# A change to a kernel

A Trainium2 kernel in Tile for eight cores. Each change is traced through the code before it is run; then its result is given, and at the end why.

## The inputs

From the reference program:

~~~python
kernel_name = 'mk_xattn_ffn_d2_seqx_r8_2cc354'
~~~

The reference program's inputs, by name, type and shape, before any split over the cores:

~~~text
x: bfloat16 [2, 512, 128]
ctx_1024: bfloat16 [2, 77, 128]
L0_xattn_Wq: bfloat16 [128, 128]
L0_xattn_bq: bfloat16 [128]
L0_xattn_Wk: bfloat16 [128, 128]
L0_xattn_bk: bfloat16 [128]
L0_xattn_Wv: bfloat16 [128, 128]
L0_xattn_bv: bfloat16 [128]
L0_xattn_scale: bfloat16 [1, 1, 128]
L0_ffn_Wr: bfloat16 [8, 128]
L0_ffn_W1: bfloat16 [8, 512, 128]
L0_ffn_W2: bfloat16 [8, 128, 256]
L1_xattn_Wq: bfloat16 [128, 128]
L1_xattn_Wkv: bfloat16 [128, 256]
L1_ffn_W1: bfloat16 [512, 128]
L1_ffn_b1: bfloat16 [512]
L1_ffn_W2: bfloat16 [128, 512]
L1_ffn_b2: bfloat16 [128]
~~~

## The kernel

This version passes the check below.

~~~python
from concourse import bass, masks, mybir
F32 = mybir.dt.float32
BF = mybir.dt.bfloat16
ACT = mybir.ActivationFunctionType
ALU = mybir.AluOpType
AX = mybir.AxisListType
ENG = mybir.EngineType
J = 77
def input_shard_spec():
    return {
        "x": ("core_a", ("core_b", "hbm"), None),
        "ctx_1024": ("core_a", None, None),
    }
def kernel(tc, ins, outs):
    nc = tc.nc
    V, S, PE, G_, SP = nc.vector, nc.scalar, nc.tensor, nc.gpsimd, nc.sync
    out = outs[0]
    PSUM = bass.MemoryType.PSUM
    with (
        tc.tile_pool(name="sb", bufs=1) as sb,
        tc.tile_pool(name="ps", bufs=2, space=PSUM) as ps,
        tc.manual_schedule(engines={ENG.PE, ENG.DVE, ENG.Activation, ENG.Pool, ENG.SP}),
    ):
        def T(shape, dt=BF, name=None):
            return sb.tile(list(shape), dt, name=name)
        def P(tag, shape=(128, 512), dt=F32):
            return ps.tile(list(shape), dt, name="p_" + tag, tag=tag)
        def cols(name, k):
            return T([128, k], F32, name=name)
        ctx, x = T([128, 128], name="ctx"), T([128, 128], name="x")
        wk, wq, wv = (T([128, 128], name=n) for n in ("wk", "wq", "wv"))
        sc, bkc, bqc = (T([128, 1], name=n) for n in ("sc", "bkc", "bqc"))
        bvr = T([1, 128], name="bvr")
        b1r, b2r = T([1, 512], name="b1r"), T([1, 128], name="b2r")
        wr = T([8, 128], name="wr")
        w1 = [T([128, 16, 128], name=f"w1_{g}") for g in range(2)]
        w2 = T([128, 8, 256], name="w2")
        lq, lkv = T([128, 128], name="lq"), T([128, 256], name="lkv")
        f1, f2 = T([128, 4, 128], name="f1"), T([128, 512], name="f2")
        W1 = ins["L0_ffn_W1"]
        SP.dma_start(out=ctx[:J], in_=ins["ctx_1024"][0])
        S.dma_start(out=wk[:], in_=ins["L0_xattn_Wk"][:])
        SP.dma_start(out=x[:], in_=ins["x"][0])
        S.dma_start(out=sc[:], in_=ins["L0_xattn_scale"][0].rearrange("a d -> d a"))
        SP.dma_start(out=wv[:], in_=ins["L0_xattn_Wv"][:])
        S.dma_start(out=wq[:], in_=ins["L0_xattn_Wq"][:])
        for g in (1, 0):
            SP.dma_start(out=w1[g][:],
                         in_=W1[:, g * 256:(g + 1) * 256, :].rearrange("e (q t) c -> e q (t c)", t=16))
        SP.dma_start(out=w2[:], in_=ins["L0_ffn_W2"][:].rearrange("e c f -> c e f"))
        SP.dma_start(out=lq[:], in_=ins["L1_xattn_Wq"][:])
        SP.dma_start(out=lkv[:], in_=ins["L1_xattn_Wkv"][:])
        SP.dma_start(out=f1[:], in_=ins["L1_ffn_W1"][:].rearrange("(p t) c -> p t c", t=4))
        SP.dma_start(out=f2[:], in_=ins["L1_ffn_W2"][:])
        S.preload_act_table_set("natural_log_exp_and_others")
        ident = T([128, 128], name="ident")
        masks.make_identity(nc, ident[:])
        G_.dma_start(out=bkc[:], in_=ins["L0_xattn_bk"][:].unsqueeze(1))
        G_.dma_start(out=bqc[:], in_=ins["L0_xattn_bq"][:].unsqueeze(1))
        G_.dma_start(out=bvr[:], in_=ins["L0_xattn_bv"][:].unsqueeze(0))
        hm = T([128, 144], F32, name="hm")
        onesr = T([1, 128], name="onesr")
        onesf = T([128, 128], F32, name="onesf")
        epsc = cols("epsc", 1)
        vaug = T([128, 144], name="vaug")
        V.memset(epsc[:], 1e-5)
        V.memset(onesr[:], 1.0)
        V.memset(hm[:], 1.0)
        V.memset(vaug[:J, 128:144], 1.0)
        V.memset(onesf[:], 1.0)
        for ap, pat in ((hm[:, 0:128], [[8, 16], [0, 8]]), (hm[:, 128:144], [[8, 16]])):
            G_.affine_select(out=ap, in_=ap, pattern=[[-s, n] for s, n in pat],
                             compare_op=ALU.is_ge, fill=0.0, base=0, channel_multiplier=1)
            G_.affine_select(out=ap, in_=ap, pattern=pat,
                             compare_op=ALU.is_ge, fill=0.0, base=7, channel_multiplier=-1)
        G_.dma_start(out=wr[:], in_=ins["L0_ffn_Wr"][:])
        identf = T([128, 128], F32, name="identf")
        G_.tensor_copy(out=identf[:], in_=ident[:])
        cm = T([128, 128], name="cm")
        G_.tensor_scalar(out=cm[:], in0=ident[:], scalar1=1.0 / 128, scalar2=None, op0=ALU.subtract)
        G_.dma_start(out=b1r[:], in_=ins["L1_ffn_b1"][:].unsqueeze(0))
        G_.dma_start(out=b2r[:], in_=ins["L1_ffn_b2"][:].unsqueeze(0))
        def rstd(xin, name):
            st, ag, rs = cols("st" + name, 6), cols("ag" + name, 2), cols("rs" + name, 2)
            V.bn_stats(out=st[:], in_=xin)
            V.bn_aggr(out=ag[:], in_=st[:])
            S.activation(out=rs[:, 0:1], in_=ag[:, 1:2], func=ACT.Ln, bias=epsc[:])
            S.activation(out=rs[:, 1:2], in_=rs[:, 0:1], func=ACT.Exp, scale=-0.5)
            return ag[:, 0:1], rs[:, 1:2]
        def norm(xin, m, rs, name):
            xn = T([128, 128], name="xn" + name)
            V.tensor_scalar(out=xn[:], in0=xin, scalar1=m, scalar2=rs, op0=ALU.subtract, op1=ALU.mult)
            pt = P("c", (128, 128), BF)
            PE.transpose(pt[:], xn[:], ident[:])
            xt = T([128, 128], name="xt" + name)
            V.tensor_copy(out=xt[:], in_=pt[:])
            return xt
        pc = P("c", (128, J), BF)
        PE.transpose(pc[:], ctx[:J], ident[:J, :J])
        ctxT = T([128, J], name="ctxT")
        V.tensor_copy(out=ctxT[:], in_=pc[:])
        pk = P("g", (128, J))
        PE.matmul(pk[:], lhsT=wk[:], rhs=ctxT[:], start=True, stop=True)
        spc = cols("spc", 6)
        S.activation(out=spc[:, 0:1], in_=sc[:], func=ACT.Abs)
        S.activation(out=spc[:, 1:2], in_=spc[:, 0:1], func=ACT.Exp, scale=-1.0)
        S.activation(out=spc[:, 2:3], in_=spc[:, 1:2], func=ACT.Ln, bias=1.0)
        mA, rA = rstd(x[:], "a")
        bc = cols("bc", 2)
        V.tensor_scalar(out=bc[:, 0:1], in0=bkc[:], scalar1=1e-6, scalar2=None, op0=ALU.add)
        k1, k2, k3, k6 = (T([128, J], name=n) for n in ("k1", "k2", "k3", "k6"))
        V.tensor_scalar(out=k1[:], in0=pk[:], scalar1=bc[:, 0:1], scalar2=1e-6, op0=ALU.add, op1=ALU.max)
        V.scalar_tensor_tensor(out=spc[:, 3:4], in0=sc[:], scalar=0.0, in1=spc[:, 2:3], op0=ALU.max, op1=ALU.add)
        V.tensor_tensor(out=k2[:], in0=k1[:], in1=k1[:], op=ALU.mult)
        V.tensor_tensor(out=k3[:], in0=k2[:], in1=k1[:], op=ALU.mult)
        S.activation(out=spc[:, 4:5], in_=spc[:, 3:4], func=ACT.Ln)
        r26 = T([128, 2], name="r26")
        rq = T([128, 1], name="rq")
        r6 = cols("r6", 1)
        S.activation(out=r26[:, 0:1], in_=spc[:, 4:5], func=ACT.Exp, scale=-2.0)
        S.activation(out=r26[:, 1:2], in_=spc[:, 4:5], func=ACT.Exp, scale=-6.0)
        S.activation(out=k6[:], in_=k3[:], func=ACT.Square)
        S.activation(out=r6[:], in_=spc[:, 4:5], func=ACT.Exp, scale=-6.0)
        pv = P("v", (128, 128))
        PE.matmul(pv[:J], lhsT=onesr[:, :J], rhs=bvr[:], start=True, stop=False)
        PE.matmul(pv[:J], lhsT=ctxT[:], rhs=wv[:], start=False, stop=True)
        pw = P("w", (128, 128), BF)
        PE.transpose(pw[:J], k3[:], ident[:])
        pab = P("c", (128, 2))
        PE.matmul(pab[:J, 0:1], lhsT=k2[:], rhs=r26[:, 0:1], start=True, stop=True)
        PE.matmul(pab[:J, 1:2], lhsT=k6[:], rhs=r26[:, 1:2], start=True, stop=True)
        xt = norm(x[:], mA, rA, "a")
        S.copy(out=vaug[:J, 0:128], in_=pv[:J])
        lnk = cols("lnk", 4)
        S.activation(out=lnk[:J, 0:2], in_=pab[:J], func=ACT.Ln)
        S.activation(out=lnk[:J, 2:3], in_=lnk[:J, 1:2], func=ACT.Exp, scale=-0.5)
        S.activation(out=lnk[:J, 3:4], in_=lnk[:J, 0:1], func=ACT.Exp, scale=0.5)
        k3T = T([128, 128], name="k3T")
        S.copy(out=k3T[:J], in_=pw[:J])
        pq = P("v", (128, 128))
        PE.matmul(pq[:], lhsT=wq[:], rhs=xt[:], start=True, stop=True)
        V.tensor_scalar(out=bc[:, 1:2], in0=bqc[:], scalar1=1e-6, scalar2=None, op0=ALU.add)
        V.tensor_scalar(out=rq[:], in0=r26[:, 0:1], scalar1=1e12, scalar2=None, op0=ALU.mult)
        vs = T([128, 144], name="vs")
        V.tensor_scalar(out=vs[:J], in0=vaug[:J], scalar1=lnk[:J, 2:3], scalar2=lnk[:J, 3:4], op0=ALU.mult, op1=ALU.mult)
        pkv = P("g", (128, 144))
        PE.matmul(pkv[:], lhsT=k3T[:J], rhs=vs[:J], start=True, stop=True)
        q1, q2, q3, q6 = (T([128, 128], name=n) for n in ("q1", "q2", "q3", "q6"))
        V.tensor_scalar(out=q1[:], in0=pq[:], scalar1=bc[:, 1:2], scalar2=1e-6, op0=ALU.add, op1=ALU.max)
        V.tensor_tensor(out=q2[:], in0=q1[:], in1=q1[:], op=ALU.mult)
        V.tensor_tensor(out=q3[:], in0=q2[:], in1=q1[:], op=ALU.mult)
        S.activation(out=q6[:], in_=q3[:], func=ACT.Square)
        kvb = T([128, 144], name="kvb")
        V.scalar_tensor_tensor(out=kvb[:], in0=pkv[:], scalar=r6[:], in1=hm[:], op0=ALU.mult, op1=ALU.mult)
        pabq = P("c", (128, 2))
        PE.matmul(pabq[:, 0:1], lhsT=q2[:], rhs=rq[:], start=True, stop=True)
        PE.matmul(pabq[:, 1:2], lhsT=q6[:], rhs=r26[:, 1:2], start=True, stop=True)
        pn = P("c", (128, 144))
        PE.matmul(pn[:], lhsT=q3[:], rhs=kvb[:], start=True, stop=True)
        lnq = cols("lnq", 4)
        S.activation(out=lnq[:, 0:2], in_=pabq[:], func=ACT.Ln)
        S.activation(out=lnq[:, 2:3], in_=lnq[:, 1:2], func=ACT.Exp, scale=0.5)
        S.activation(out=lnq[:, 3:4], in_=lnq[:, 0:1], func=ACT.Exp, scale=-0.5)
        w1t = [T([128, 16, 128], name=f"w1t_{g}") for g in range(2)]
        w2t = T([128, 16, 128], name="w2t")
        w2v = w2[:].rearrange("c e (q t) -> c (e q) t", t=16)
        def prep(dst, src, k, eng):
            p = P("w", (128, 4, 128), BF)
            for t in range(4):
                PE.transpose(p[:, t, :], src(4 * k + t), ident[:])
            d = dst[:, 4 * k:4 * k + 4, :]
            if eng is S:
                S.copy(out=d, in_=p[:])
            else:
                eng.tensor_copy(out=d, in_=p[:])
        def prep_g(k, eng):
            prep(w1t[1], lambda t: w1[1][:, t, :], k, eng)
        def prep_v(k, eng):
            prep(w1t[0], lambda t: w1[0][:, t, :], k, eng)
        def prep_2(k, eng):
            prep(w2t, lambda t: w2v[:, :, t], k, eng)
        wrs = T([8, 4], F32, name="wrs")
        V.tensor_reduce(out=wrs[:, 0:1], in_=wr[:], axis=AX.X, op=ALU.add)
        V.tensor_scalar(out=wrs[:, 1:2], in0=wrs[:, 0:1], scalar1=1.0 / 128, scalar2=None, op0=ALU.mult)
        wrc = T([8, 128], F32, name="wrc")
        V.tensor_scalar(out=wrc[:], in0=wr[:], scalar1=wrs[:, 1:2], scalar2=None, op0=ALU.subtract)
        pw = P("w", (128, 8))
        PE.transpose(pw[:], wrc[:], identf[:8, :8])
        wrt = cols("wrt", 8)
        S.copy(out=wrt[:], in_=pw[:])
        prep_g(0, S)
        den = cols("den", 16)
        V.scalar_tensor_tensor(out=den[:], in0=lnq[:, 2:3].to_broadcast([128, 16]), scalar=lnq[:, 3:4],
                               in1=pn[:, 128:144], op0=ALU.mult, op1=ALU.add)
        rden = T([128, 16, 1], F32, name="rden")
        V.reciprocal(out=rden[:, :, 0], in_=den[:])
        at = T([128, 16, 8], F32, name="at")
        V.tensor_tensor(out=at[:], in0=pn[:, 0:128].rearrange("p (h d) -> p h d", d=8),
                        in1=rden[:].to_broadcast([128, 16, 8]), op=ALU.mult)
        x1 = T([128, 128], F32, name="x1")
        V.tensor_tensor(out=x1[:], in0=at[:].rearrange("p h d -> p (h d)"), in1=x[:], op=ALU.add)
        prep_g(1, S)
        px = P("g", (128, 128))
        PE.transpose(px[:], x1[:], identf[:])
        mB, rB = rstd(x1[:], "b")
        x1t = T([128, 128], F32, name="x1t")
        S.copy(out=x1t[:], in_=px[:])
        S.preload_act_table_set("silu_and_others")
        prep_g(2, S)
        xt = norm(x1[:], mB, rB, "b")
        plg = P("c", (128, 8))
        PE.matmul(plg[:], lhsT=x1t[:], rhs=wrt[:], start=True, stop=True)
        mx, rt = cols("mx", 8), cols("rt", 4)
        hr = cols("hr", 1)
        V.tensor_scalar(out=hr[:], in0=rB, scalar1=0.5, scalar2=None, op0=ALU.mult)
        V.max(out=mx[:], in_=plg[:])
        V.tensor_scalar(out=rt[:, 0:1], in0=mx[:, 0:1], scalar1=mx[:, 1:2], scalar2=hr[:], op0=ALU.subtract, op1=ALU.mult)
        prep_g(3, S)
        S.activation(out=rt[:, 1:2], in_=rt[:, 0:1], func=ACT.Tanh)
        ra, rb = T([128, 8, 1], F32, name="ra"), T([128, 8, 1], F32, name="rb")
        V.tensor_scalar(out=ra[:, :, 0], in0=plg[:], scalar1=mx[:, 1:2], scalar2=0.5, op0=ALU.is_ge, op1=ALU.mult)
        V.scalar_tensor_tensor(out=rb[:, :, 0], in0=plg[:], scalar=mx[:, 0:1], in1=ra[:, :, 0], op0=ALU.is_ge, op1=ALU.subtract)
        prep_v(0, V)
        rw = T([128, 8, 16], BF, name="rw")
        V.scalar_tensor_tensor(out=rw[:], in0=rb[:].to_broadcast([128, 8, 16]), scalar=rt[:, 1:2],
                               in1=ra[:].to_broadcast([128, 8, 16]), op0=ALU.mult, op1=ALU.add)
        prw = P("c", (128, 128))
        PE.matmul(prw[:], lhsT=rw[:].rearrange("p e q -> p (e q)"), rhs=ident[:], start=True, stop=True)
        rwb = T([128, 1, 128], BF, name="rwb")
        pgs, pvs = [], []
        def gate(k):
            pg = P("g", (128, 4, 128))
            for t in range(4):
                PE.matmul(pg[:, t, :], lhsT=w1t[1][:, 4 * k + t, :], rhs=xt[:], start=True, stop=True)
            s = T([128, 4, 128], name=f"silu{k}")
            S.activation(out=s[:], in_=pg[:], func=ACT.Silu)
            return s
        def val(k):
            p = P("v", (128, 4, 128))
            for t in range(4):
                PE.matmul(p[:, t, :], lhsT=w1t[0][:, 4 * k + t, :], rhs=xt[:], start=True, stop=True)
            return p
        po = P("c", (128, 128))
        def down(k, a):
            for t in range(4):
                PE.matmul(po[:], lhsT=a[:, t, :], rhs=w2t[:, 4 * k + t, :], start=(k + t == 0), stop=(k + t == 6))
        def prod(k, s, p):
            a = T([128, 4, 128], name=f"sv{k}")
            V.tensor_tensor(out=a[:], in0=p[:], in1=s[:], op=ALU.mult)
            return a
        def weigh(k, a):
            b = T([128, 4, 128], name=f"act{k}")
            V.tensor_tensor(out=b[:], in0=a[:], in1=rwb[:].to_broadcast([128, 4, 128]), op=ALU.mult)
            return b
        s0 = gate(0)
        p0 = val(0)
        prep_v(1, V)
        prep_v(2, S)
        s1 = gate(1)
        p1 = val(1)
        a0 = prod(0, s0, p0)
        V.tensor_copy(out=rwb[:, 0, :], in_=prw[:])
        prep_v(3, S)
        s2 = gate(2)
        prep_2(0, S)
        a1 = prod(1, s1, p1)
        b0 = weigh(0, a0)
        p2 = val(2)
        s3 = gate(3)
        b1 = weigh(1, a1)
        prep_2(1, S)
        prep_2(2, S)
        p3 = val(3)
        a2 = prod(2, s2, p2)
        down(0, b0)
        down(1, b1)
        b2 = weigh(2, a2)
        prep_2(3, S)
        S.preload_act_table_set("natural_log_exp_and_others")
        a3 = prod(3, s3, p3)
        down(2, b2)
        b3 = weigh(3, a3)
        down(3, b3)
        x2b = T([128, 128], name="x2b")
        x2 = T([128, 128], F32, name="x2")
        pl = P("w", (128, 128))
        PE.matmul(pl[:], lhsT=lq[:], rhs=cm[:], start=True, stop=True)
        lqT = T([128, 128], name="lqT")
        S.copy(out=lqT[:], in_=pl[:])
        pl = P("w", (128, J))
        PE.matmul(pl[:], lhsT=lkv[:, 0:128], rhs=ctxT[:], start=True, stop=True)
        lk = T([128, J], name="lk")
        S.copy(out=lk[:], in_=pl[:])
        pl = P("w", (128, J))
        PE.matmul(pl[:], lhsT=lqT[:], rhs=lk[:], start=True, stop=True)
        G = T([128, J], name="G")
        S.mul(out=G[:], in_=pl[:], mul=float(128 ** -0.5))
        pl = P("v", (128, 128))
        PE.matmul(pl[:J], lhsT=ctxT[:], rhs=lkv[:, 128:256], start=True, stop=True)
        lv1 = T([128, 128], name="lv1")
        S.copy(out=lv1[:J], in_=pl[:J])
        fsrc = (f1[:].rearrange("p t c -> p (t c)"), f2[:])
        fs = cols("fs", 6)
        qa = [T([128, 512], name=f"qa{i}") for i in range(2)]
        qb = [T([128, 512], name=f"qb{i}") for i in range(2)]
        qt = [T([128, 4, 128], name=f"qt{i}") for i in range(2)]
        for i in range(2):
            S.activation(out=qa[i][:], in_=fsrc[i], func=ACT.Abs, accum_out=fs[:, i:i + 1])
        pm = P("g", (128, 2))
        PE.matmul(pm[:], lhsT=onesf[:], rhs=fs[:, 0:2], start=True, stop=True)
        V.tensor_tensor(out=x2b[:], in0=po[:], in1=x1[:], op=ALU.add)
        pt = P("c", (128, 128), BF)
        PE.transpose(pt[:], x2b[:], ident[:])
        V.tensor_tensor(out=x2[:], in0=po[:], in1=x1[:], op=ALU.add)
        x2T = T([128, 128], name="x2T")
        S.copy(out=x2T[:], in_=pt[:])
        mC, rC = rstd(x2[:], "c")
        pS = P("c", (128, J))
        PE.matmul(pS[:], lhsT=x2T[:], rhs=G[:], start=True, stop=True)
        sm = cols("sm", 4)
        V.tensor_reduce(out=sm[:, 0:1], in_=pS[:], axis=AX.X, op=ALU.max, negate=True)
        V.tensor_tensor(out=sm[:, 3:4], in0=sm[:, 0:1], in1=rC, op=ALU.mult)
        pr = T([128, J], name="pr")
        S.activation(out=pr[:], in_=pS[:], func=ACT.Exp, bias=sm[:, 3:4], scale=rC, accum_out=sm[:, 1:2])
        V.tensor_scalar(out=fs[:, 2:4], in0=pm[:], scalar1=1.0 / 65536, scalar2=1e-8, op0=ALU.mult, op1=ALU.max)
        V.reciprocal(out=fs[:, 4:6], in_=fs[:, 2:4])
        for i in range(2):
            G_.tensor_scalar(out=qa[i][:], in0=fsrc[i], scalar1=fs[:, 4 + i:5 + i], scalar2=192.0, op0=ALU.mult, op1=ALU.add)
            G_.tensor_scalar(out=qb[i][:], in0=qa[i][:], scalar1=193.0, scalar2=191.0, op0=ALU.min, op1=ALU.max)
        pT = P("c", (128, 128), BF)
        PE.transpose(pT[:J], pr[:], ident[:])
        prT = T([128, 128], name="prT")
        V.tensor_copy(out=prT[:J], in_=pT[:J])
        V.reciprocal(out=sm[:, 2:3], in_=sm[:, 1:2])
        pO = P("c", (128, 128))
        PE.matmul(pO[:], lhsT=prT[:J], rhs=lv1[:J], start=True, stop=True)
        pF = P("v", (128, 128))
        PE.matmul(pF[:], lhsT=onesr[:], rhs=b2r[:], start=True, stop=False)
        b1v = b1r[:].rearrange("a (p t) -> a p t", t=4)
        ph = [P("g", (128, 2, 128)) for _ in range(2)]
        for t in range(4):
            PE.matmul(ph[t // 2][:, t % 2, :], lhsT=b1v[:, :, t], rhs=onesr[:], start=(t % 2 == 0), stop=False)
        x3 = T([128, 128], F32, name="x3")
        V.scalar_tensor_tensor(out=x3[:], in0=pO[:], scalar=sm[:, 2:3], in1=x2[:], op0=ALU.mult, op1=ALU.add)
        mD, rD = rstd(x3[:], "d")
        S.preload_act_table_set("gelu_and_others")
        for i in range(2):
            p = P("w", (128, 4, 128), BF)
            for t in range(4):
                src = qb[i][:, t * 128:(t + 1) * 128] if i == 0 else qb[i][:].rearrange("c (p t) -> c p t", t=4)[:, :, t]
                PE.transpose(p[:, t, :], src, ident[:])
            V.tensor_scalar(out=qt[i][:], in0=p[:], scalar1=192.0, scalar2=None, op0=ALU.subtract)
        xt = norm(x3[:], mD, rD, "d")
        hs = []
        for k in range(2):
            for t in (2 * k, 2 * k + 1):
                PE.matmul(ph[k][:, t % 2, :], lhsT=qt[0][:, t, :], rhs=xt[:], start=False, stop=(t % 2 == 1))
            h = T([128, 2, 128], name=f"h{k}")
            S.activation(out=h[:], in_=ph[k][:], func=ACT.Gelu)
            hs.append(h)
        for k in range(2):
            for t in range(2):
                PE.matmul(pF[:], lhsT=hs[k][:, t, :], rhs=qt[1][:, 2 * k + t, :], start=False, stop=(k + t == 2))
        mine = T([128, 128], name="mine")
        V.tensor_tensor(out=mine[:], in0=pF[:], in1=x3[:], op=ALU.add)
        every = T([128, 8, 128], name="every")
        with tc.collective(replica_groups=[list(range(8))], shared_outs=[every[:]], sems=1) as cc:
            (recv,) = cc.sems
            cc.remote_dma_broadcast_einops(every[:], mine[:], remote_sem=recv, repeat="R p f -> S p R f")
            cc.wait_inc(recv, 16, acquire=[every[:]])
        SP.dma_start(out=out[:, :, :].flatten_outer_dims().rearrange("(r p) d -> p r d", p=128), in_=every[:])
~~~

## The check

Each version is built for the chip and then run in the instruction-level simulator with its race detector on. The run must end, and the outputs must be finite and agree with the reference within bounds. A version can fail by a data race, a semaphore race, a deadlock, NaN or inf, wrong values, a read of memory that it has not written, or a refusal by the build. The simulator fills memory that was never written with NaN and refuses most reads of bytes that still belong to an earlier tile. Tile gives a tile its slot at its first write; tiles of one tag take their slots in the order in which the code first writes them, while other ready work may be reordered; a deadlock over slots is found when the kernel is built.

## Change 1, to the kernel above

~~~diff
--- before.py
+++ after.py
@@ -38,60 +38,80 @@
         lq, lkv = T([128, 128], name="lq"), T([128, 256], name="lkv")
         f1, f2 = T([128, 4, 128], name="f1"), T([128, 512], name="f2")
         W1 = ins["L0_ffn_W1"]
-        SP.dma_start(out=ctx[:J], in_=ins["ctx_1024"][0])
-        S.dma_start(out=wk[:], in_=ins["L0_xattn_Wk"][:])
-        SP.dma_start(out=x[:], in_=ins["x"][0])
-        S.dma_start(out=sc[:], in_=ins["L0_xattn_scale"][0].rearrange("a d -> d a"))
-        SP.dma_start(out=wv[:], in_=ins["L0_xattn_Wv"][:])
-        S.dma_start(out=wq[:], in_=ins["L0_xattn_Wq"][:])
-        for g in (1, 0):
-            SP.dma_start(out=w1[g][:],
-                         in_=W1[:, g * 256:(g + 1) * 256, :].rearrange("e (q t) c -> e q (t c)", t=16))
-        SP.dma_start(out=w2[:], in_=ins["L0_ffn_W2"][:].rearrange("e c f -> c e f"))
-        SP.dma_start(out=lq[:], in_=ins["L1_xattn_Wq"][:])
-        SP.dma_start(out=lkv[:], in_=ins["L1_xattn_Wkv"][:])
-        SP.dma_start(out=f1[:], in_=ins["L1_ffn_W1"][:].rearrange("(p t) c -> p t c", t=4))
-        SP.dma_start(out=f2[:], in_=ins["L1_ffn_W2"][:])
+        loads = (
+            (ctx[:J], ins["ctx_1024"][0]),
+            (sc[:], ins["L0_xattn_scale"][0].rearrange("a d -> d a")),
+            (wk[:], ins["L0_xattn_Wk"][:]),
+            (x[:], ins["x"][0]),
+            (wv[:], ins["L0_xattn_Wv"][:]),
+            (wq[:], ins["L0_xattn_Wq"][:]),
+            (w1[1][:], W1[:, 256:512, :].rearrange("e (q t) c -> e q (t c)", t=16)),
+            (w1[0][:], W1[:, 0:256, :].rearrange("e (q t) c -> e q (t c)", t=16)),
+            (w2[:], ins["L0_ffn_W2"][:].rearrange("e c f -> c e f")),
+            (lq[:], ins["L1_xattn_Wq"][:]),
+            (lkv[:], ins["L1_xattn_Wkv"][:]),
+            (f1[:], ins["L1_ffn_W1"][:].rearrange("(p t) c -> p t c", t=4)),
+            (f2[:], ins["L1_ffn_W2"][:]),
+        )
+        for o, i in loads:
+            SP.dma_start(out=o, in_=i)
         S.preload_act_table_set("natural_log_exp_and_others")
         ident = T([128, 128], name="ident")
-        masks.make_identity(nc, ident[:])
-        G_.dma_start(out=bkc[:], in_=ins["L0_xattn_bk"][:].unsqueeze(1))
-        G_.dma_start(out=bqc[:], in_=ins["L0_xattn_bq"][:].unsqueeze(1))
-        G_.dma_start(out=bvr[:], in_=ins["L0_xattn_bv"][:].unsqueeze(0))
+        identf = T([128, 128], F32, name="identf")
         hm = T([128, 144], F32, name="hm")
         onesr = T([1, 128], name="onesr")
         onesf = T([128, 128], F32, name="onesf")
-        epsc = cols("epsc", 1)
+        onesc = T([128, 1], name="onesc")
         vaug = T([128, 144], name="vaug")
-        V.memset(epsc[:], 1e-5)
+        stats = {n: cols("st" + n, 12) for n in "abcd"}
+        pw_half = cols("pw_half", 2)
+        nhalf = pw_half[:, 0:1]
+        V.memset(ident[:], 1.0)
+        V.memset(identf[:], 1.0)
+        V.memset(hm[:], 1.0)
+        for n in "abcd":
+            V.memset(stats[n][:, 6:12], 0.0)
+            V.memset(stats[n][:, 8:9], 128 * 1e-5)
+        V.memset(pw_half[:, 0:1], -0.5)
+        V.memset(pw_half[:, 1:2], 0.5)
         V.memset(onesr[:], 1.0)
-        V.memset(hm[:], 1.0)
+        V.memset(onesc[:], 1.0)
         V.memset(vaug[:J, 128:144], 1.0)
         V.memset(onesf[:], 1.0)
+        G_.dma_start(out=bkc[:], in_=ins["L0_xattn_bk"][:].unsqueeze(1))
+        G_.affine_select(out=ident[:], in_=ident[:], pattern=[[-1, 128]], compare_op=ALU.is_equal, fill=0.0,
+                         base=0, channel_multiplier=1)
+        G_.dma_start(out=wr[:], in_=ins["L0_ffn_Wr"][:])
+        G_.dma_start(out=bvr[:], in_=ins["L0_xattn_bv"][:].unsqueeze(0))
+        G_.dma_start(out=bqc[:], in_=ins["L0_xattn_bq"][:].unsqueeze(1))
         for ap, pat in ((hm[:, 0:128], [[8, 16], [0, 8]]), (hm[:, 128:144], [[8, 16]])):
             G_.affine_select(out=ap, in_=ap, pattern=[[-s, n] for s, n in pat],
                              compare_op=ALU.is_ge, fill=0.0, base=0, channel_multiplier=1)
             G_.affine_select(out=ap, in_=ap, pattern=pat,
                              compare_op=ALU.is_ge, fill=0.0, base=7, channel_multiplier=-1)
-        G_.dma_start(out=wr[:], in_=ins["L0_ffn_Wr"][:])
-        identf = T([128, 128], F32, name="identf")
-        G_.tensor_copy(out=identf[:], in_=ident[:])
-        cm = T([128, 128], name="cm")
-        G_.tensor_scalar(out=cm[:], in0=ident[:], scalar1=1.0 / 128, scalar2=None, op0=ALU.subtract)
-        G_.dma_start(out=b1r[:], in_=ins["L1_ffn_b1"][:].unsqueeze(0))
-        G_.dma_start(out=b2r[:], in_=ins["L1_ffn_b2"][:].unsqueeze(0))
-        def rstd(xin, name):
-            st, ag, rs = cols("st" + name, 6), cols("ag" + name, 2), cols("rs" + name, 2)
-            V.bn_stats(out=st[:], in_=xin)
+        G_.affine_select(out=identf[:], in_=identf[:], pattern=[[-1, 128]], compare_op=ALU.is_equal, fill=0.0,
+                         base=0, channel_multiplier=1)
+        def moments(xin, name):
+            st, ag = stats[name], cols("ag" + name, 2)
+            V.bn_stats(out=st[:, 0:6], in_=xin)
             V.bn_aggr(out=ag[:], in_=st[:])
-            S.activation(out=rs[:, 0:1], in_=ag[:, 1:2], func=ACT.Ln, bias=epsc[:])
+            return ag
+        def rstd_act(ag, name):
+            rs = cols("rs" + name, 2)
+            S.activation(out=rs[:, 0:1], in_=ag[:, 1:2], func=ACT.Ln)
             S.activation(out=rs[:, 1:2], in_=rs[:, 0:1], func=ACT.Exp, scale=-0.5)
-            return ag[:, 0:1], rs[:, 1:2]
+            return rs[:, 1:2]
+        def rstd_pool(ag, name):
+            rs = cols("rs" + name, 1)
+            G_.tensor_tensor(out=rs[:], in0=ag[:, 1:2], in1=nhalf, op=ALU.pow)
+            return rs[:]
         def norm(xin, m, rs, name):
             xn = T([128, 128], name="xn" + name)
             V.tensor_scalar(out=xn[:], in0=xin, scalar1=m, scalar2=rs, op0=ALU.subtract, op1=ALU.mult)
             pt = P("c", (128, 128), BF)
             PE.transpose(pt[:], xn[:], ident[:])
+            return pt
+        def xT(pt, name):
             xt = T([128, 128], name="xt" + name)
             V.tensor_copy(out=xt[:], in_=pt[:])
             return xt
@@ -99,57 +119,60 @@
         PE.transpose(pc[:], ctx[:J], ident[:J, :J])
         ctxT = T([128, J], name="ctxT")
         V.tensor_copy(out=ctxT[:], in_=pc[:])
-        pk = P("g", (128, J))
-        PE.matmul(pk[:], lhsT=wk[:], rhs=ctxT[:], start=True, stop=True)
         spc = cols("spc", 6)
         S.activation(out=spc[:, 0:1], in_=sc[:], func=ACT.Abs)
         S.activation(out=spc[:, 1:2], in_=spc[:, 0:1], func=ACT.Exp, scale=-1.0)
         S.activation(out=spc[:, 2:3], in_=spc[:, 1:2], func=ACT.Ln, bias=1.0)
-        mA, rA = rstd(x[:], "a")
         bc = cols("bc", 2)
         V.tensor_scalar(out=bc[:, 0:1], in0=bkc[:], scalar1=1e-6, scalar2=None, op0=ALU.add)
+        pk = P("g", (128, J))
+        PE.matmul(pk[:], lhsT=wk[:], rhs=ctxT[:], start=True, stop=True)
         k1, k2, k3, k6 = (T([128, J], name=n) for n in ("k1", "k2", "k3", "k6"))
         V.tensor_scalar(out=k1[:], in0=pk[:], scalar1=bc[:, 0:1], scalar2=1e-6, op0=ALU.add, op1=ALU.max)
         V.scalar_tensor_tensor(out=spc[:, 3:4], in0=sc[:], scalar=0.0, in1=spc[:, 2:3], op0=ALU.max, op1=ALU.add)
         V.tensor_tensor(out=k2[:], in0=k1[:], in1=k1[:], op=ALU.mult)
-        V.tensor_tensor(out=k3[:], in0=k2[:], in1=k1[:], op=ALU.mult)
         S.activation(out=spc[:, 4:5], in_=spc[:, 3:4], func=ACT.Ln)
         r26 = T([128, 2], name="r26")
         rq = T([128, 1], name="rq")
         r6 = cols("r6", 1)
         S.activation(out=r26[:, 0:1], in_=spc[:, 4:5], func=ACT.Exp, scale=-2.0)
         S.activation(out=r26[:, 1:2], in_=spc[:, 4:5], func=ACT.Exp, scale=-6.0)
+        V.tensor_tensor(out=k3[:], in0=k2[:], in1=k1[:], op=ALU.mult)
+        agA = moments(x[:], "a")
         S.activation(out=k6[:], in_=k3[:], func=ACT.Square)
-        S.activation(out=r6[:], in_=spc[:, 4:5], func=ACT.Exp, scale=-6.0)
+        rA = rstd_act(agA, "a")
         pv = P("v", (128, 128))
-        PE.matmul(pv[:J], lhsT=onesr[:, :J], rhs=bvr[:], start=True, stop=False)
-        PE.matmul(pv[:J], lhsT=ctxT[:], rhs=wv[:], start=False, stop=True)
+        PE.matmul(pv[:J], lhsT=ctxT[:], rhs=wv[:], start=True, stop=False)
+        PE.matmul(pv[:J], lhsT=onesr[:, :J], rhs=bvr[:], start=False, stop=True)
         pw = P("w", (128, 128), BF)
         PE.transpose(pw[:J], k3[:], ident[:])
         pab = P("c", (128, 2))
         PE.matmul(pab[:J, 0:1], lhsT=k2[:], rhs=r26[:, 0:1], start=True, stop=True)
         PE.matmul(pab[:J, 1:2], lhsT=k6[:], rhs=r26[:, 1:2], start=True, stop=True)
-        xt = norm(x[:], mA, rA, "a")
-        S.copy(out=vaug[:J, 0:128], in_=pv[:J])
+        ptA = norm(x[:], agA[:, 0:1], rA, "a")
         lnk = cols("lnk", 4)
         S.activation(out=lnk[:J, 0:2], in_=pab[:J], func=ACT.Ln)
         S.activation(out=lnk[:J, 2:3], in_=lnk[:J, 1:2], func=ACT.Exp, scale=-0.5)
         S.activation(out=lnk[:J, 3:4], in_=lnk[:J, 0:1], func=ACT.Exp, scale=0.5)
+        S.activation(out=r6[:], in_=spc[:, 4:5], func=ACT.Exp, scale=-6.0)
+        S.preload_act_table_set("silu_and_others")
+        V.tensor_copy(out=vaug[:J, 0:128], in_=pv[:J])
         k3T = T([128, 128], name="k3T")
-        S.copy(out=k3T[:J], in_=pw[:J])
+        V.tensor_copy(out=k3T[:J], in_=pw[:J])
+        xt = xT(ptA, "a")
         pq = P("v", (128, 128))
         PE.matmul(pq[:], lhsT=wq[:], rhs=xt[:], start=True, stop=True)
-        V.tensor_scalar(out=bc[:, 1:2], in0=bqc[:], scalar1=1e-6, scalar2=None, op0=ALU.add)
-        V.tensor_scalar(out=rq[:], in0=r26[:, 0:1], scalar1=1e12, scalar2=None, op0=ALU.mult)
         vs = T([128, 144], name="vs")
         V.tensor_scalar(out=vs[:J], in0=vaug[:J], scalar1=lnk[:J, 2:3], scalar2=lnk[:J, 3:4], op0=ALU.mult, op1=ALU.mult)
+        V.tensor_scalar(out=bc[:, 1:2], in0=bqc[:], scalar1=1e-6, scalar2=None, op0=ALU.add)
         pkv = P("g", (128, 144))
         PE.matmul(pkv[:], lhsT=k3T[:J], rhs=vs[:J], start=True, stop=True)
         q1, q2, q3, q6 = (T([128, 128], name=n) for n in ("q1", "q2", "q3", "q6"))
         V.tensor_scalar(out=q1[:], in0=pq[:], scalar1=bc[:, 1:2], scalar2=1e-6, op0=ALU.add, op1=ALU.max)
         V.tensor_tensor(out=q2[:], in0=q1[:], in1=q1[:], op=ALU.mult)
+        V.tensor_scalar(out=rq[:], in0=r26[:, 0:1], scalar1=1e12, scalar2=None, op0=ALU.mult)
         V.tensor_tensor(out=q3[:], in0=q2[:], in1=q1[:], op=ALU.mult)
-        S.activation(out=q6[:], in_=q3[:], func=ACT.Square)
+        V.tensor_tensor(out=q6[:], in0=q3[:], in1=q3[:], op=ALU.mult)
         kvb = T([128, 144], name="kvb")
         V.scalar_tensor_tensor(out=kvb[:], in0=pkv[:], scalar=r6[:], in1=hm[:], op0=ALU.mult, op1=ALU.mult)
         pabq = P("c", (128, 2))
@@ -158,37 +181,44 @@
         pn = P("c", (128, 144))
         PE.matmul(pn[:], lhsT=q3[:], rhs=kvb[:], start=True, stop=True)
         lnq = cols("lnq", 4)
-        S.activation(out=lnq[:, 0:2], in_=pabq[:], func=ACT.Ln)
-        S.activation(out=lnq[:, 2:3], in_=lnq[:, 1:2], func=ACT.Exp, scale=0.5)
-        S.activation(out=lnq[:, 3:4], in_=lnq[:, 0:1], func=ACT.Exp, scale=-0.5)
+        V.tensor_copy(out=lnq[:, 0:2], in_=pabq[:])
+        G_.tensor_tensor(out=lnq[:, 2:4], in0=lnq[:, 0:2], in1=pw_half[:], op=ALU.pow)
+        G_.dma_start(out=b1r[:], in_=ins["L1_ffn_b1"][:].unsqueeze(0))
+        G_.dma_start(out=b2r[:], in_=ins["L1_ffn_b2"][:].unsqueeze(0))
+        cm = T([128, 128], name="cm")
+        G_.tensor_scalar(out=cm[:], in0=identf[:], scalar1=1.0, scalar2=-1.0 / 128, op0=ALU.mult, op1=ALU.add)
         w1t = [T([128, 16, 128], name=f"w1t_{g}") for g in range(2)]
         w2t = T([128, 16, 128], name="w2t")
         w2v = w2[:].rearrange("c e (q t) -> c (e q) t", t=16)
-        def prep(dst, src, k, eng):
+        def copy(eng, out, in_):
+            if eng is S:
+                S.copy(out=out, in_=in_)
+            else:
+                eng.tensor_copy(out=out, in_=in_)
+        def prep(dst, src, k):
             p = P("w", (128, 4, 128), BF)
             for t in range(4):
                 PE.transpose(p[:, t, :], src(4 * k + t), ident[:])
-            d = dst[:, 4 * k:4 * k + 4, :]
-            if eng is S:
-                S.copy(out=d, in_=p[:])
-            else:
-                eng.tensor_copy(out=d, in_=p[:])
-        def prep_g(k, eng):
-            prep(w1t[1], lambda t: w1[1][:, t, :], k, eng)
-        def prep_v(k, eng):
-            prep(w1t[0], lambda t: w1[0][:, t, :], k, eng)
-        def prep_2(k, eng):
-            prep(w2t, lambda t: w2v[:, :, t], k, eng)
+            return dst[:, 4 * k:4 * k + 4, :], p
+        def prep_g(k):
+            return prep(w1t[1], lambda t: w1[1][:, t, :], k)
+        def prep_v(k):
+            return prep(w1t[0], lambda t: w1[0][:, t, :], k)
+        def prep_2(k):
+            return prep(w2t, lambda t: w2v[:, :, t], k)
+        def evac(eng, dp):
+            copy(eng, dp[0], dp[1][:])
+        g0 = prep_g(0)
+        evac(S, g0)
+        g1 = prep_g(1)
+        evac(S, g1)
+        g2 = prep_g(2)
+        evac(S, g2)
         wrs = T([8, 4], F32, name="wrs")
-        V.tensor_reduce(out=wrs[:, 0:1], in_=wr[:], axis=AX.X, op=ALU.add)
-        V.tensor_scalar(out=wrs[:, 1:2], in0=wrs[:, 0:1], scalar1=1.0 / 128, scalar2=None, op0=ALU.mult)
         wrc = T([8, 128], F32, name="wrc")
-        V.tensor_scalar(out=wrc[:], in0=wr[:], scalar1=wrs[:, 1:2], scalar2=None, op0=ALU.subtract)
-        pw = P("w", (128, 8))
-        PE.transpose(pw[:], wrc[:], identf[:8, :8])
-        wrt = cols("wrt", 8)
-        S.copy(out=wrt[:], in_=pw[:])
-        prep_g(0, S)
+        V.tensor_reduce(out=wrs[:, 0:1], in_=wr[:], axis=AX.X, op=ALU.add, negate=True)
+        V.scalar_tensor_tensor(out=wrc[:], in0=wrs[:, 0:1].to_broadcast([8, 128]), scalar=1.0 / 128, in1=wr[:],
+                               op0=ALU.mult, op1=ALU.add)
         den = cols("den", 16)
         V.scalar_tensor_tensor(out=den[:], in0=lnq[:, 2:3].to_broadcast([128, 16]), scalar=lnq[:, 3:4],
                                in1=pn[:, 128:144], op0=ALU.mult, op1=ALU.add)
@@ -197,37 +227,39 @@
         at = T([128, 16, 8], F32, name="at")
         V.tensor_tensor(out=at[:], in0=pn[:, 0:128].rearrange("p (h d) -> p h d", d=8),
                         in1=rden[:].to_broadcast([128, 16, 8]), op=ALU.mult)
+        pwr = P("v", (128, 8))
+        PE.transpose(pwr[:], wrc[:], identf[:8, :8])
+        wrt = cols("wrt", 8)
+        S.copy(out=wrt[:], in_=pwr[:])
         x1 = T([128, 128], F32, name="x1")
         V.tensor_tensor(out=x1[:], in0=at[:].rearrange("p h d -> p (h d)"), in1=x[:], op=ALU.add)
-        prep_g(1, S)
+        g3 = prep_g(3)
+        evac(S, g3)
         px = P("g", (128, 128))
         PE.transpose(px[:], x1[:], identf[:])
-        mB, rB = rstd(x1[:], "b")
+        agB = moments(x1[:], "b")
+        rB = rstd_pool(agB, "b")
         x1t = T([128, 128], F32, name="x1t")
         S.copy(out=x1t[:], in_=px[:])
-        S.preload_act_table_set("silu_and_others")
-        prep_g(2, S)
-        xt = norm(x1[:], mB, rB, "b")
         plg = P("c", (128, 8))
+        v0 = prep_v(0)
+        evac(V, v0)
         PE.matmul(plg[:], lhsT=x1t[:], rhs=wrt[:], start=True, stop=True)
+        v1 = prep_v(1)
+        evac(V, v1)
         mx, rt = cols("mx", 8), cols("rt", 4)
         hr = cols("hr", 1)
+        ptB = norm(x1[:], agB[:, 0:1], rB, "b")
+        V.max(out=mx[:], in_=plg[:])
         V.tensor_scalar(out=hr[:], in0=rB, scalar1=0.5, scalar2=None, op0=ALU.mult)
-        V.max(out=mx[:], in_=plg[:])
         V.tensor_scalar(out=rt[:, 0:1], in0=mx[:, 0:1], scalar1=mx[:, 1:2], scalar2=hr[:], op0=ALU.subtract, op1=ALU.mult)
-        prep_g(3, S)
+        xt = xT(ptB, "b")
+        v2 = prep_v(2)
+        evac(S, v2)
         S.activation(out=rt[:, 1:2], in_=rt[:, 0:1], func=ACT.Tanh)
         ra, rb = T([128, 8, 1], F32, name="ra"), T([128, 8, 1], F32, name="rb")
         V.tensor_scalar(out=ra[:, :, 0], in0=plg[:], scalar1=mx[:, 1:2], scalar2=0.5, op0=ALU.is_ge, op1=ALU.mult)
         V.scalar_tensor_tensor(out=rb[:, :, 0], in0=plg[:], scalar=mx[:, 0:1], in1=ra[:, :, 0], op0=ALU.is_ge, op1=ALU.subtract)
-        prep_v(0, V)
-        rw = T([128, 8, 16], BF, name="rw")
-        V.scalar_tensor_tensor(out=rw[:], in0=rb[:].to_broadcast([128, 8, 16]), scalar=rt[:, 1:2],
-                               in1=ra[:].to_broadcast([128, 8, 16]), op0=ALU.mult, op1=ALU.add)
-        prw = P("c", (128, 128))
-        PE.matmul(prw[:], lhsT=rw[:].rearrange("p e q -> p (e q)"), rhs=ident[:], start=True, stop=True)
-        rwb = T([128, 1, 128], BF, name="rwb")
-        pgs, pvs = [], []
         def gate(k):
             pg = P("g", (128, 4, 128))
             for t in range(4):
@@ -248,41 +280,47 @@
             a = T([128, 4, 128], name=f"sv{k}")
             V.tensor_tensor(out=a[:], in0=p[:], in1=s[:], op=ALU.mult)
             return a
-        def weigh(k, a):
+        def weigh(k, a, eng=V):
             b = T([128, 4, 128], name=f"act{k}")
-            V.tensor_tensor(out=b[:], in0=a[:], in1=rwb[:].to_broadcast([128, 4, 128]), op=ALU.mult)
+            eng.tensor_tensor(out=b[:], in0=a[:], in1=rwb[:].to_broadcast([128, 4, 128]), op=ALU.mult)
             return b
         s0 = gate(0)
         p0 = val(0)
-        prep_v(1, V)
-        prep_v(2, S)
+        rw = T([128, 8, 16], BF, name="rw")
+        V.scalar_tensor_tensor(out=rw[:], in0=rb[:].to_broadcast([128, 8, 16]), scalar=rt[:, 1:2],
+                               in1=ra[:].to_broadcast([128, 8, 16]), op0=ALU.mult, op1=ALU.add)
+        prw = P("c", (128, 128))
+        rwb = T([128, 1, 128], BF, name="rwb")
+        w20 = prep_2(0)
+        evac(V, w20)
         s1 = gate(1)
+        PE.matmul(prw[:], lhsT=rw[:].rearrange("p e q -> p (e q)"), rhs=ident[:], start=True, stop=True)
         p1 = val(1)
+        v3 = prep_v(3)
+        evac(S, v3)
         a0 = prod(0, s0, p0)
         V.tensor_copy(out=rwb[:, 0, :], in_=prw[:])
-        prep_v(3, S)
         s2 = gate(2)
-        prep_2(0, S)
         a1 = prod(1, s1, p1)
+        p2 = val(2)
         b0 = weigh(0, a0)
-        p2 = val(2)
+        b1 = weigh(1, a1, G_)
         s3 = gate(3)
-        b1 = weigh(1, a1)
-        prep_2(1, S)
-        prep_2(2, S)
+        w21 = prep_2(1)
+        evac(S, w21)
         p3 = val(3)
         a2 = prod(2, s2, p2)
+        b2 = weigh(2, a2)
+        w22 = prep_2(2)
+        evac(S, w22)
+        w23 = prep_2(3)
+        evac(S, w23)
         down(0, b0)
         down(1, b1)
-        b2 = weigh(2, a2)
-        prep_2(3, S)
         S.preload_act_table_set("natural_log_exp_and_others")
         a3 = prod(3, s3, p3)
         down(2, b2)
         b3 = weigh(3, a3)
-        down(3, b3)
-        x2b = T([128, 128], name="x2b")
-        x2 = T([128, 128], F32, name="x2")
         pl = P("w", (128, 128))
         PE.matmul(pl[:], lhsT=lq[:], rhs=cm[:], start=True, stop=True)
         lqT = T([128, 128], name="lqT")
@@ -291,42 +329,64 @@
         PE.matmul(pl[:], lhsT=lkv[:, 0:128], rhs=ctxT[:], start=True, stop=True)
         lk = T([128, J], name="lk")
         S.copy(out=lk[:], in_=pl[:])
+        down(3, b3)
+        pl = P("w", (128, 128))
+        PE.matmul(pl[:J], lhsT=ctxT[:], rhs=lkv[:, 128:256], start=True, stop=True)
+        lv1 = T([128, 128], name="lv1")
+        S.copy(out=lv1[:J], in_=pl[:J])
         pl = P("w", (128, J))
         PE.matmul(pl[:], lhsT=lqT[:], rhs=lk[:], start=True, stop=True)
         G = T([128, J], name="G")
         S.mul(out=G[:], in_=pl[:], mul=float(128 ** -0.5))
-        pl = P("v", (128, 128))
-        PE.matmul(pl[:J], lhsT=ctxT[:], rhs=lkv[:, 128:256], start=True, stop=True)
-        lv1 = T([128, 128], name="lv1")
-        S.copy(out=lv1[:J], in_=pl[:J])
         fsrc = (f1[:].rearrange("p t c -> p (t c)"), f2[:])
         fs = cols("fs", 6)
+        fn = [T([128, 512], name=f"fn{i}") for i in range(2)]
+        fa = [T([128, 512], name=f"fa{i}") for i in range(2)]
         qa = [T([128, 512], name=f"qa{i}") for i in range(2)]
         qb = [T([128, 512], name=f"qb{i}") for i in range(2)]
         qt = [T([128, 4, 128], name=f"qt{i}") for i in range(2)]
+        pm = P("g", (128, 2))
         for i in range(2):
-            S.activation(out=qa[i][:], in_=fsrc[i], func=ACT.Abs, accum_out=fs[:, i:i + 1])
-        pm = P("g", (128, 2))
-        PE.matmul(pm[:], lhsT=onesf[:], rhs=fs[:, 0:2], start=True, stop=True)
+            G_.tensor_scalar(out=fn[i][:], in0=fsrc[i], scalar1=-1.0, scalar2=0.0, op0=ALU.mult, op1=ALU.add)
+            G_.tensor_tensor(out=fa[i][:], in0=fsrc[i], in1=fn[i][:], op=ALU.max)
+            for t in range(4):
+                PE.matmul(pm[:, i:i + 1], lhsT=fa[i][:, t * 128:(t + 1) * 128], rhs=onesc[:], start=(t == 0), stop=(t == 3))
+        x2b = T([128, 128], name="x2b")
+        x2 = T([128, 128], F32, name="x2")
         V.tensor_tensor(out=x2b[:], in0=po[:], in1=x1[:], op=ALU.add)
         pt = P("c", (128, 128), BF)
         PE.transpose(pt[:], x2b[:], ident[:])
         V.tensor_tensor(out=x2[:], in0=po[:], in1=x1[:], op=ALU.add)
         x2T = T([128, 128], name="x2T")
         S.copy(out=x2T[:], in_=pt[:])
-        mC, rC = rstd(x2[:], "c")
+        agC = moments(x2[:], "c")
+        rC = rstd_act(agC, "c")
         pS = P("c", (128, J))
         PE.matmul(pS[:], lhsT=x2T[:], rhs=G[:], start=True, stop=True)
+        pms = cols("pms", 2)
+        V.tensor_copy(out=pms[:], in_=pm[:])
+        pm2 = P("g", (128, 2))
+        PE.matmul(pm2[:], lhsT=onesf[:], rhs=pms[:], start=True, stop=True)
         sm = cols("sm", 4)
         V.tensor_reduce(out=sm[:, 0:1], in_=pS[:], axis=AX.X, op=ALU.max, negate=True)
         V.tensor_tensor(out=sm[:, 3:4], in0=sm[:, 0:1], in1=rC, op=ALU.mult)
         pr = T([128, J], name="pr")
         S.activation(out=pr[:], in_=pS[:], func=ACT.Exp, bias=sm[:, 3:4], scale=rC, accum_out=sm[:, 1:2])
-        V.tensor_scalar(out=fs[:, 2:4], in0=pm[:], scalar1=1.0 / 65536, scalar2=1e-8, op0=ALU.mult, op1=ALU.max)
+        S.preload_act_table_set("gelu_and_others")
+        V.tensor_scalar(out=fs[:, 2:4], in0=pm2[:], scalar1=1.0 / 65536, scalar2=1e-8, op0=ALU.mult, op1=ALU.max)
         V.reciprocal(out=fs[:, 4:6], in_=fs[:, 2:4])
-        for i in range(2):
-            G_.tensor_scalar(out=qa[i][:], in0=fsrc[i], scalar1=fs[:, 4 + i:5 + i], scalar2=192.0, op0=ALU.mult, op1=ALU.add)
-            G_.tensor_scalar(out=qb[i][:], in0=qa[i][:], scalar1=193.0, scalar2=191.0, op0=ALU.min, op1=ALU.max)
+        def quant(i):
+            V.tensor_scalar(out=qa[i][:], in0=fsrc[i], scalar1=fs[:, 4 + i:5 + i], scalar2=192.0, op0=ALU.mult, op1=ALU.add)
+            V.tensor_scalar(out=qb[i][:], in0=qa[i][:], scalar1=193.0, scalar2=191.0, op0=ALU.min, op1=ALU.max)
+        def flip(i):
+            p = P("w", (128, 4, 128), BF)
+            for t in range(4):
+                src = qb[i][:, t * 128:(t + 1) * 128] if i == 0 else qb[i][:].rearrange("c (p t) -> c p t", t=4)[:, :, t]
+                PE.transpose(p[:, t, :], src, ident[:])
+            return p
+        def shift(i, p):
+            V.tensor_scalar(out=qt[i][:], in0=p[:], scalar1=192.0, scalar2=None, op0=ALU.subtract)
+        quant(0)
         pT = P("c", (128, 128), BF)
         PE.transpose(pT[:J], pr[:], ident[:])
         prT = T([128, 128], name="prT")
@@ -340,17 +400,17 @@
         ph = [P("g", (128, 2, 128)) for _ in range(2)]
         for t in range(4):
             PE.matmul(ph[t // 2][:, t % 2, :], lhsT=b1v[:, :, t], rhs=onesr[:], start=(t % 2 == 0), stop=False)
+        fl0 = flip(0)
         x3 = T([128, 128], F32, name="x3")
         V.scalar_tensor_tensor(out=x3[:], in0=pO[:], scalar=sm[:, 2:3], in1=x2[:], op0=ALU.mult, op1=ALU.add)
-        mD, rD = rstd(x3[:], "d")
-        S.preload_act_table_set("gelu_and_others")
-        for i in range(2):
-            p = P("w", (128, 4, 128), BF)
-            for t in range(4):
-                src = qb[i][:, t * 128:(t + 1) * 128] if i == 0 else qb[i][:].rearrange("c (p t) -> c p t", t=4)[:, :, t]
-                PE.transpose(p[:, t, :], src, ident[:])
-            V.tensor_scalar(out=qt[i][:], in0=p[:], scalar1=192.0, scalar2=None, op0=ALU.subtract)
-        xt = norm(x3[:], mD, rD, "d")
+        agD = moments(x3[:], "d")
+        rD = rstd_pool(agD, "d")
+        quant(1)
+        fl1 = flip(1)
+        shift(0, fl0)
+        ptD = norm(x3[:], agD[:, 0:1], rD, "d")
+        shift(1, fl1)
+        xt = xT(ptD, "d")
         hs = []
         for k in range(2):
             for t in (2 * k, 2 * k + 1):
~~~

### Trace

1. Hunks in order.
   - Loads: 13 DMAs, all on `SP`.
   - Constants: `ident`, `identf` from memset plus `affine_select`; new `stats`, `pw_half`, `onesc`; `epsc` gone.
   - Norm helpers: `rstd` split into `moments`, `rstd_act`, `rstd_pool`; `norm` split into `norm` and `xT`.
   - Layer 0 attention: reordered; `pv` accumulation order swapped; `lnq` by `pow` on Pool; `cm` from `identf`.
   - FFN: prep split into transposes and `evac`; `pwr` moves to tag `v`; prep order, `prw`, `weigh(1)` on Pool.
   - Layer 1: `lv1` source moves to tag `w`; absolute sums by Pool and PE (`fn`, `fa`, `pm`, `pms`, `pm2`); `quant` on Vector; `flip`, `shift`.

2. Constants. `V.memset(ident[:], 1.0)` precedes the select with `pattern=[[-1, 128]]`, base 0, multiplier 1. At partition p, column i the test is p - i == 0, so 1 stays on the diagonal and 0.0 fills the rest. `identf` is the same. Each has one writer chain before `PE.transpose(pc...)` and `PE.transpose(pwr...)`, and Tile tracks the accesses.

3. Is epsilon lost, since `Ln` no longer has `bias=epsc[:]`? `stats` has 12 columns: `bn_stats` fills 0:6, memsets fill 6:12 with zero and column 8 with 128*1e-5. Read as (count, mean, count*variance) triples, column 8 is the third member of a triple with count 0. The aggregate is then variance + 128e-5/128 = variance + 1e-5, with the mean unchanged. All 12 columns are written before `bn_aggr`. The Trainium skill does not say how `bn_aggr` combines triples; a merge forming a ratio over the two zero-count triples alone would give 0/0, whereas a running or summed merge keeps 128 in the divisor. No printed line shows the former.

4. Are the `pow` exponents swapped? `pw_half` is (-0.5, 0.5). Old: column 2 = pabq1^0.5, column 3 = pabq0^-0.5. New: column 2 = pabq0^-0.5, column 3 = pabq1^0.5. The only reader is `den`, which multiplies columns 2 and 3, so the product is unchanged. Bases are sums of positive terms (`q1` is at least 1e-6), and the variance is at least about 1e-5. Pool's operands: `lnq`, `ag`, `pw_half`, all SBUF; PSUM is copied by `V.tensor_copy(out=lnq[:, 0:2], in_=pabq[:])` first, which respects the Trainium skill's PSUM page: GpSimd cannot reach PSUM.

5. Activation tables. `silu_and_others` now loads after `r6`. Between it and the reload of the Ln/Exp set, ScalarE runs copies, Tanh and Silu only, since `lnq` and `rB` went to Pool. After `gelu_and_others` only Gelu remains, because `rD` is on Pool and `pr`'s Exp precedes it.

6. Tag `c`, two slots, first writes in order: pc, pab, ptA, pabq, pn, plg, ptB, prw, po, pt, pS, pT, pO, ptD. ptA needs pc freed (`ctxT` copy, earlier). pabq needs pab's Ln. pn needs `xT(ptA)`, ahead of `pq`. plg needs the `lnq` copy. ptB needs `den` and `at`. prw needs `xT(ptB)`, ahead of `rw` on Vector. po is created before prw but written at `down(0, b0)`, after the prw matmul; it needs plg's readers up to `rb`. pt needs the `rwb` copy, pS needs `x2b` and `x2`, pT needs the `x2T` copy, pO needs `pr`, ptD needs `prT`. No reader depends on a later PE instruction than the one waiting.

7. Tag `w`: pw, g0, g1, g2, g3, v0, v1, v2, w20, v3, w21, w22, w23, four `pl`, fl0, fl1. g1 waits for `k3T`; g2 for g0's copy. v2 waits for v0's copy on Vector, which is ahead of `norm` there. w20 waits for v1, v3 for v2, w21 for w20, w23 for w21. fl0 waits for `lv1`'s copy, fl1 for `G`. Each copy is issued right after its transposes, except `k3T`'s and `shift`, and no third `w` tile follows fl1.

8. Tags `v` and `g`. `v`: pv, pq, pwr, p0..p3, pF. p1 waits for the `wrt` copy; p2 for `a0`; p3 for `a1`; pF for `a2`. `g`: pk, pkv, px, pg0..pg3, pm, pm2, ph0, ph1. pg1 waits for `x1t`; pm for silu2; pm2 for silu3; ph0 for `pms`; ph1 for the `fs[:, 2:4]` read. All precede.

9. Cross-engine cycle around `prw`? PE runs gate 0, val 0, w20, gate 1, prw. `rw` needs Tanh on ScalarE, which follows v2's copy and precedes Silu 0; v2's transposes precede gate 0. Vector then copies w20, and only afterwards `a0`. There is no ring. At the tail, Vector runs `x3`, moments, `quant(1)`, `shift(0)`, `xnd`, `shift(1)`; PE runs fl0, fl1, ptD. `quant(1)` needs no later PE work, and `xnd` waits only on Pool's pow.

10. Accumulation. `pm[:, 0:1]` runs t = 0..3 with start at 0 and stop at 3; then column 1 starts. The Trainium skill says on PSUM that a first matmul clears bits, not data, over the whole bank; column 0 is already complete, so its sum stays. Column i holds, per m, the sum over p and t of |f|; `onesf` sums 128 partitions into all rows, and division by 65536 = 128*512 gives the mean. `fa` is max(f, -f), exact in bf16. `fs[:, 0:2]` is now unwritten, and every read is of 2:4 or 4:6.

11. Remaining values. `wrs` is the negated sum, so `wrc` = wr - sum/128. `cm` = identf - 1/128. `q6` is q3 squared on Vector. `pv` starts with the ctxT product over the same [77,128] region, then adds the bias. `quant` on Vector keeps the rounding at spacing 1 around 192. `down` reads w2t groups 0..3 after w20..w23 wrote them; start and stop still fall on its first and last matmuls. `weigh(1, a1, G_)` uses SBUF operands. `rwb` is bound before its first call.

12. Weighing. No slot ring, unwritten read or altered formula was found. The riskiest new access is `bn_aggr` over `st[:]` with the zero-count triples; the memset of 6:12 and of column 8 closes its initialisation, while its merge arithmetic and Pool's `pow` rest on behaviour that is not printed. Forecast: it passes, with a small remainder for NaN or a build refusal.

Verdict before the run: it passes the check (chance of passing: 82 in 100).

### Result

The version was refused by the build.

~~~text
AssertionError: tensor_tensor on nc.gpsimd: max with in0 dt.bfloat16, in1 dt.bfloat16 and out dt.bfloat16 has no Pool-engine datapath: with a floating-point out the Pool engine runs only pow, or add, subtract and mult on floating-point inputs (neuron-cc: NCC_IBIR766 "the Pool engine only supports pow/add/subtract/mult for float TensorTensor", or NCC_IXCG966 / NCC_IXCG083 when in0 is a 32- or 64-bit integer); use nc.vector.tensor_tensor
~~~

## Trying a fix

The message refuses a `max` between two bf16 tensors with a bf16 output on `nc.gpsimd`: for a floating-point output, Pool's `tensor_tensor` runs only pow, add, subtract and mult. The change brought this in with `G_.tensor_tensor(out=fa[i][:], in0=fsrc[i], in1=fn[i][:], op=ALU.max)`, where `f1`, `f2`, `fn` and `fa` are all bf16. The other Pool `tensor_tensor` calls use pow or mult, so they keep to the list. A repair can form |f| on Pool with listed tensor operations. With fn = max(2f, 0), fn - f is f for positive f and -f otherwise, exact in bf16 barring overflow. The unpatched kernel already ran mult and max in Pool's `tensor_scalar`. Moving the `max` to Vector would also be legal, but this keeps the absolute values on Pool as the change intended.

~~~diff
--- before.py
+++ after.py
@@ -348,6 +348,6 @@
         pm = P("g", (128, 2))
         for i in range(2):
-            G_.tensor_scalar(out=fn[i][:], in0=fsrc[i], scalar1=-1.0, scalar2=0.0, op0=ALU.mult, op1=ALU.add)
-            G_.tensor_tensor(out=fa[i][:], in0=fsrc[i], in1=fn[i][:], op=ALU.max)
+            G_.tensor_scalar(out=fn[i][:], in0=fsrc[i], scalar1=2.0, scalar2=0.0, op0=ALU.mult, op1=ALU.max)
+            G_.tensor_tensor(out=fa[i][:], in0=fn[i][:], in1=fsrc[i], op=ALU.subtract)
             for t in range(4):
                 PE.matmul(pm[:, i:i + 1], lhsT=fa[i][:, t * 128:(t + 1) * 128], rhs=onesc[:], start=(t == 0), stop=(t == 3))
~~~

The Pool tensor operation is now a subtract of floating-point inputs, which the message lists as legal. Tiles, shapes, engines and the order of writes stay as they were, so slots and space are unchanged. The new pairing of mult with max in one Pool `tensor_scalar` is a small risk. The larger one is a fault hidden so far: the zero-count triples in `bn_aggr`, or a refusal among later lines that the build had not reached. A pass is likely. Chance of passing: 84 in 100.

The patched version passed the check.

The patched version passed, so the build takes the new mult-and-max `tensor_scalar` and the subtract on Pool, and the check found no second fault in the later lines. The precedent that the try cites for `max` in Pool's `tensor_scalar` is the `qb` line of the kernel before change 1; change 1 moved that line to Vector, so the version being patched had no such call on Pool. It was not run on a chip. The patch cures the fault for the check and gives up nothing of the change: the absolute values stay on Pool. `V.tensor_tensor` with the original max, the message's own suggestion, is another place to mend; no run tested it.

## Why change 1 failed

The deciding rule comes from the build's message: with a floating-point output, Pool's two-tensor form takes a short list of operations, and the larger of two tensors is not among them. Before the change, both absolute sums came from ScalarE, through `ACT.Abs` with `accum_out`, and no printed call on `G_` was a `tensor_tensor`, so the rule had nothing to refuse.

On a chip. The build refuses this version, so no program exists and nothing reaches a chip.

The trace in hindsight. Step 10 missed the fault. It wrote "`fa` is max(f, -f), exact in bf16" and checked the arithmetic and the matmul flags, but never asked whether Pool's two-tensor form takes `ALU.max` on floating-point operands. Step 4 tested the operands of Pool's `pow` calls for their values and their memory, not whether Pool runs the operation, and step 11 cleared `weigh(1, a1, G_)` with "uses SBUF operands"; that call is legal, but its memory alone does not show it.

The printed line gives the engine (`G_`), the instruction and the operation, and `T`'s default gives the dtype. In the kernel before the change the printed compute calls on `G_` are `tensor_copy`, `tensor_scalar` and `affine_select`, so each two-tensor Pool call was new and had no precedent.

Step 12 named `bn_aggr` and `pow` as the open risks, and its forecast of a pass was wrong. The patched version keeps both and passes. The deciding steps 6 to 8, on the slots, hold.

To carry over. When a change puts `tensor_tensor` on Pool with a floating-point output, check the operation as well as the operands' memory: pow, or add, subtract and mult on floating-point inputs, are accepted and max is refused. The one-tensor `tensor_scalar` with max was accepted here, so each instruction form needs its own check.
